# A change to a kernel

A Trainium2 kernel in raw Bass. Each change is traced through the code before it is run; then its result is given, and at the end why.

## The inputs

The reference program's inputs, by name, type and shape:

~~~text
x: float32 [6250, 256]
src: int32 [106250]
dst: int32 [106250]
edge_attr_2: float32 [106250, 2]
L0_gnn_W_forward: float32 [64, 256]
L0_gnn_W_reverse: float32 [64, 256]
L0_gnn_attn_forward: float32 [1, 4, 64]
L0_ffn_W_gat: float32 [256, 16]
L0_ffn_att_src: float32 [4, 4]
L0_ffn_att_dst: float32 [4, 4]
L0_ffn_b_gat: float32 [16]
L0_ffn_ln_gamma: float32 [16]
L0_ffn_ln_beta: float32 [16]
L0_ffn_W1: float32 [4, 256, 512]
L0_ffn_b1: float32 [4, 512]
L0_ffn_W2: float32 [4, 512, 256]
L0_ffn_b2: float32 [4, 256]
L0_ffn_edge_index: int32 [2, 131072]
L1_gnn_W: float32 [256, 256]
L1_gnn_b: float32 [256]
L1_gnn_bn_w: float32 [256]
L1_gnn_bn_b: float32 [256]
L1_ffn_router_w1: float32 [256, 128]
L1_ffn_router_b1: float32 [128]
L1_ffn_router_w2: float32 [128, 6]
L1_ffn_router_b2: float32 [6]
L1_ffn_expert_w1: float32 [6, 256, 256]
L1_ffn_expert_b1: float32 [6, 256]
L1_ffn_expert_w2: float32 [6, 256, 256]
L1_ffn_expert_b2: float32 [6, 256]
L1_ffn_expert_w3: float32 [6, 256, 256]
L1_ffn_expert_b3: float32 [6, 256]
~~~

## The kernel

This version passes the check below. Parts that the changes do not touch are left out, as marked.

~~~python
import concourse.bass as bass
from concourse import mybir
from contextlib import ExitStack
F32 = mybir.dt.float32
I32 = mybir.dt.int32
ALU = mybir.AluOpType
ACT = mybir.ActivationFunctionType
AX = mybir.AxisListType
RED = bass.bass_isa.ReduceOp
P = 128
N = 6250
D = 256
KD = D // P
NB = 50
VB = N // P
VR = N - VB * P
T = 8
GE = P * T
E1 = 106250
G1 = 104
E2 = 131072 + N
G2 = 136
H = 4
OF = 64
MC = OF + H
AC = H * OF + H
W = 2 * P
EX0 = 4
HB = NB // 2
SC = EX0 * H + H
F0 = 512
M0 = F0 // P
# ... lines 33 to 38 stand in the diff
    def __call__(self, ins):
        self.mark(ins)
        self.eng.wait_ge(self.sem, self.base + self.n)
    def mark(self, ins):
        ins.then_inc(self.sem, 1)
        self.n += 1
def at(i, k=1):
    return bass.ds(i * k, k)
# ... lines 47 to 58 stand in the diff
        st = m.sb("st", [P, NB, 6])
        t0 = m.sb("t0", [P, NB])
        t1 = m.sb("t1", [P, NB])
        stats_in = m.sem("stats_in")
        step = m.sem("step")
        var_ready = m.sem("var_ready")
        std_ready = m.sem("std_ready")
        block = stack.enter_context(nc.Block())
        @block.vector
        def _(dve):
            with dve.Fori(0, NB) as n:
                nc.vector.bn_stats(st[:, at(n), :], X[:, at(n), :]).then_inc(stats_in, 1)
# ... lines 71 to 76 left out
            nc.vector.tensor_scalar(t0[:, :], t0[:, :], 1.0 / D, LN_EPS, ALU.mult, ALU.add).then_inc(var_ready, 1)
# ... lines 78 to 82 left out
        def _(act):
            act.wait_ge(var_ready, 1)
            nc.scalar.activation(t1[:, :], t0[:, :], ACT.Sqrt).then_inc(std_ready, 1)
def normalize_project(nc, prefix, X, rstd, nmr, ident, wproj, ncol, table, tcol, keep, parts, k0,
                      HT):
    with ExitStack() as stack:
# ... lines 89 to 91 left out
        rows = [m.sb(f"rows{s}", [P, tcol]) for s in range(2)]
# ... lines 93 to 102 left out
        block = stack.enter_context(nc.Block())
# ... lines 104 to 140 left out
        def _(dve):
# ... lines 142 to 144 left out
            with dve.Fori(0, HB) as i:
                for s in range(2):
# ... lines 147 to 155 left out
                    nc.vector.tensor_copy(rows[s][:, :], psO[s][:, 0:tcol]).then_inc(rows_ready, 1)
        @block.sync
        def _(sp):
            for s in range(2):
                sp.sem_inc(stored[s], 16)
            with sp.Fori(0, HB) as i:
                for s in range(2):
                    n = i * 2 + s
                    sp.wait_ge(rows_ready, n + 3)
                    sp.dma_start(table[at(n, P), :], rows[s][:, :]).then_inc(stored[s], 16)
            for s in range(2):
                sp.wait_ge(stored[s], 16 * (HB + 1))
def gates(nc, prefix, S, GT, ex, tri):
    with ExitStack() as stack:
# ... lines 170 to 173 left out
        top = m.sb("top", [P, NB])
        d = m.sb("d", [P, NB, ex])
        step = m.sem("step")
        d_ready = m.sem("d_ready")
        exp_ready = m.sem("exp_ready")
        block = stack.enter_context(nc.Block())
        wide = [P, NB, ex, ex]
        @block.vector
        def _(dve):
# ... lines 183 to 186 left out
            nc.vector.tensor_tensor(d[:, :, :], S[:, :, :], top[:, :].unsqueeze(2).to_broadcast([P, NB, ex]),
                                    ALU.subtract).then_inc(d_ready, 1)
# ... lines 189 to 196 left out
            link(nc.vector.tensor_reduce(top[:, :], GT[:, :, :], AX.X, ALU.add))
            link(nc.vector.reciprocal(top[:, :], top[:, :]))
            link(nc.vector.tensor_tensor(GT[:, :, :], GT[:, :, :],
                                         top[:, :].unsqueeze(2).to_broadcast([P, NB, ex]), ALU.mult))
        @block.scalar
# ... lines 202 to 377 stand in the diff
        loaded = m.sem("loaded")
        step = m.sem("step")
        big_ready = m.sem("big_ready")
        all_ready = m.sem("all_ready")
        block = stack.enter_context(nc.Block())
        @block.sync
        def _(sp):
            sp.dma_start(attr[:, :, :], attr_in.rearrange("p (e c) -> p e c", c=2)).then_inc(loaded, 16)
# ... lines 386 to 391 stand in the diff
            nc.vector.tensor_reduce(big[:, 2 * H:], attr[:, :, :].rearrange("p e c -> p c e"), AX.X, ALU.max,
                                    apply_absolute_value=True).then_inc(big_ready, 1)
            dve.wait_ge(all_ready, 1)
            link(nc.vector.tensor_tensor(t0[:, :, :], all_big[:, 0:2 * H].rearrange("p (a h) -> p a h", a=2),
                                         all_big[:, 2 * H:].unsqueeze(2).to_broadcast([P, 2, H]), ALU.mult))
            link(nc.vector.tensor_tensor(shift[:, :], t0[:, 0, :], t0[:, 1, :], ALU.add))
        @block.gpsimd
# ... lines 399 to 416 stand in the diff
            link = Steps(dve, step)
# ... lines 418 to 427 stand in the diff
            for hd in range(H):
                link.mark(nc.vector.tensor_tensor(ACC[:, :, hd * OF:(hd + 1) * OF], ACC[:, :, hd * OF:(hd + 1) * OF],
# ... lines 430 to 443 stand in the diff
        top = m.sb("top", [P, H])
        all_top = m.sb("all_top", [P, H])
        t0 = m.sb("t0", [P, NB, H])
        rows = m.sb("rows", [P, NB, 2 * H])
        step = m.sem("step")
        top_ready = m.sem("top_ready")
        all_ready = m.sem("all_ready")
        rows_ready = m.sem("rows_ready")
        stored = m.sem("stored")
        block = stack.enter_context(nc.Block())
        @block.vector
        def _(dve):
            link = Steps(dve, step)
            nc.vector.tensor_reduce(top[:, :], keep[:, :, 0:H].rearrange("p n c -> p c n"), AX.X,
                                    ALU.max).then_inc(top_ready, 1)
            dve.wait_ge(all_ready, 1)
            link(nc.vector.tensor_tensor(t0[:, :, :], keep[:, :, H:2 * H],
                                         all_top[:, :].unsqueeze(1).to_broadcast([P, NB, H]), ALU.add))
            nc.vector.tensor_copy(rows[:, :, 0:H], keep[:, :, H:2 * H]).then_inc(rows_ready, 1)
# ... lines 463 to 465 left out
        def _(pool):
            pool.wait_ge(top_ready, 1)
            nc.gpsimd.partition_all_reduce(all_top[:, :], top[:, :], P, RED.max).then_inc(all_ready, 1)
        @block.sync
        def _(sp):
            sp.wait_ge(rows_ready, 2)
            sp.dma_start(table_dst.rearrange("(n p) c -> p n c", p=P), rows[:, :, :]).then_inc(stored, 16)
            sp.wait_ge(stored, 16)
def routing_graph(nc, prefix, table_src, table_dst, src_in, dst_in, AGG):
    with ExitStack() as stack:
        m = Mem(nc, stack, prefix)
        V = EX0 * H
        src = m.sb("src", [P, (G2 + 2) * T], I32)
        dst = m.sb("dst", [P, (G2 + 2) * T], I32)
# ... lines 480 to 482 left out
        iotai = m.sb("iotai", [P, W], I32)
        iota = m.sb("iota", [P, W])
        stage = [[m.sb(f"stage{s}{e}", [P, T], I32) for e in range(2)] for s in range(2)]
        rows = [m.sb(f"rows{s}", [P, T, V + H]) for s in range(2)]
        rowd = [m.sb(f"rowd{s}", [P, T, 2 * H]) for s in range(2)]
        hot = [m.sb(f"hot{s}", [P, T, W]) for s in range(2)]
        hoth = m.sb("hoth", [P, T, HB])
        sco = m.sb("sco", [P, T, H])
        sc2 = m.sb("sc2", [P, T, H])
        val = m.sb("val", [P, T, SC])
        wide = [m.sb(f"wide{s}", [P, T, HB, SC]) for s in range(2)]
        zero = m.sb("zero", [P, HB * SC])
        sums = m.ps("sums", [P, 2, 512])
        loaded = m.sem("loaded")
        iota_done = m.sem("iota_done")
        step = m.sem("step")
        staged = m.sem("staged")
        landed = [m.sem(f"landed{s}") for s in range(2)]
        rows_used = m.sem("rows_used")
        gathering = m.sem("gathering")
        scores_ready = m.sem("scores_ready")
        weights_ready = m.sem("weights_ready")
        zero_ready = m.sem("zero_ready")
        wide_ready = m.sem("wide_ready")
        summed = m.sem("summed")
        copied = m.sem("copied")
        block = stack.enter_context(nc.Block())
        @block.sync
        def _(sp):
            sp.dma_start(src[:, :], src_in).then_inc(loaded, 16)
            sp.dma_start(dst[:, :], dst_in).then_inc(loaded, 16)
# ... lines 514 to 545 left out
            def put(s, at_columns):
                for k, of in enumerate((src, dst)):
                    nc.vector.tensor_scalar(stage[s][k][:, :], of[:, at_columns], N - 1, 0,
                                            ALU.min, ALU.max).then_inc(staged, 1)
# ... lines 550 to 593 left out
        def _(act):
            def group(n, peeled):
                act.wait_ge(scores_ready, n + 1)
                if not peeled:
                    act.wait_ge(wide_ready, n)
                nc.scalar.activation(val[:, :, V:], sc2[:, :, :], ACT.Exp).then_inc(weights_ready, 1)
            group(0, True)
            with act.Fori(1, G2) as n:
                group(n, False)
# ... lines 603 to 621 left out
def routing_scores(nc, prefix, AGG, b_gat, gamma, beta, S):
    with ExitStack() as stack:
        m = Mem(nc, stack, prefix)
        V = EX0 * H
# ... lines 626 to 628 left out
        rec = m.sb("rec", [P, NB, H])
        t0 = m.sb("t0", [P, NB])
        t1 = m.sb("t1", [P, NB])
        step = m.sem("step")
        var_ready = m.sem("var_ready")
        std_ready = m.sem("std_ready")
        block = stack.enter_context(nc.Block())
# ... lines 636 to 659 left out
        def _(act):
            act.wait_ge(var_ready, 1)
            nc.scalar.activation(t1[:, :], t0[:, :], ACT.Sqrt).then_inc(std_ready, 1)
def experts(nc, prefix, X, HT, GT, ex, sizes, weights, biases, out_bias, funcs, out_dram):
    with ExitStack() as stack:
        m = Mem(nc, stack, prefix)
        L = len(sizes)
# ... lines 667 to 671 left out
        order = [(l, e - l) for e in range(ex + L) for l in reversed(range(L + 1)) if 0 <= e - l < ex]
# ... lines 673 to 683 left out
        block = stack.enter_context(nc.Block())
# ... lines 685 to 748 left out
            def _(sp):
                with sp.Fori(0, VB // 2) as i:
                    sp.wait_ge(y_added, i * (2 * ex) + (2 * ex + 4))
                    sp.dma_start(out_dram[at(i, W), :].rearrange("(b p) d -> p b d", p=P),
                                 X[:, at(i, 2), :]).then_inc(stored, 16)
                sp.wait_ge(y_added, (VB // 2 + 1) * (2 * ex) + 4)
                sp.dma_start(out_dram[VB * P:N, :], X[0:VR, VB, :]).then_inc(stored, 16)
                sp.wait_ge(stored, 16 * (VB // 2 + 1))
# ... lines 757 to 760 left out
        top = m.sb("top", [P, NB])
# ... lines 762 to 767 left out
        step = m.sem("step")
        d_ready = m.sem("d_ready")
        exp_ready = m.sem("exp_ready")
        block = stack.enter_context(nc.Block())
# ... lines 772 to 794 left out
        def _(act):
            act.sem_inc(hid_ready, 2)
            def pair(n, s):
                act.wait_ge(made, n + 1)
                act.wait_ge(logits_ready, n + 1)
                nc.scalar.activation(hid[s][:, :], psH[s][:, :], ACT.Relu, bias=b1[:, 0:1]).then_inc(hid_ready, 1)
            groups(act, pair)
            act.wait_ge(d_ready, 1)
            nc.scalar.activation(LG[:, :, :], LG[:, :, :], ACT.Exp).then_inc(exp_ready, 1)
# ... lines 804 to 827 left out
        block = stack.enter_context(nc.Block())
        @block.scalar
        def _(act):
            with act.Fori(0, NB) as n:
                nc.scalar.activation(ACC[:, at(n), :], X[:, at(n), :], ACT.Identity, bias=nmr[:, at(n)],
                                     scale=rstd[:, at(n)]).then_inc(ready, 1)
        @block.sync
        def _(sp):
            with sp.Fori(0, HB) as i:
                sp.wait_ge(ready, i * 2 + 2)
                sp.dma_start(table[at(i, W), :].rearrange("(b p) d -> p b d", p=P),
                             ACC[:, at(i, 2), :]).then_inc(stored, 16)
            sp.wait_ge(stored, 16 * HB)
# ... lines 841 to 843 left out
        rows = [m.sb(f"rows{s}", [P, D]) for s in range(2)]
# ... lines 845 to 858 left out
        step = m.sem("step")
# ... lines 860 to 864 left out
        added = m.sem("added")
        block = stack.enter_context(nc.Block())
# ... lines 867 to 958 left out
        loaded = m.sem("loaded")
        block = stack.enter_context(nc.Block())
        @block.sync
        def _(sp):
            for to, of in pairs:
                sp.dma_start(to, of).then_inc(loaded, 16)
            sp.wait_ge(loaded, 16 * len(pairs))
def constants(nc, prefix, ident, ACC, tri, ex):
    with ExitStack() as stack:
# ... lines 968 to 971 left out
        block = stack.enter_context(nc.Block())
        @block.gpsimd
        def _(pool):
            nc.gpsimd.memset(ident[:, :], 0.0).then_inc(zeroed, 1)
            pool.wait_ge(zeroed, 1)
            nc.gpsimd.affine_select(out=ident[:, :], in_=ident[:, :], compare_op=ALU.not_equal, fill=1.0,
                                    base=0, pattern=[[-1, P]], channel_multiplier=1).then_inc(ident_done, 1)
        @block.vector
        def _(dve):
            nc.vector.memset(ACC[:, :, :], 0.0)
            nc.vector.memset(tri[:, :, :], 0.0).then_inc(tri_zeroed, 1)
            dve.wait_ge(tri_zeroed, 1)
            for i in range(1, ex):
                nc.vector.memset(tri[:, i, 0:i], 1.0)
def score_columns(nc, prefix, wf, attn, wproj, wgat, att, wg):
    with ExitStack() as stack:
        m = Mem(nc, stack, prefix)
        V = EX0 * H
        prod = m.sb("prod", [P, KD, 2, V])
        psA = m.ps("psA", [P, 2, KD, H])
        made = m.sem("made")
        step = m.sem("step")
        block = stack.enter_context(nc.Block())
        @block.tensor
        def _(pe):
            for a in range(2):
                for k in range(KD):
                    last = nc.tensor.matmul(psA[:, a, k, :], wf[:, a, k * P:(k + 1) * P], attn[:, :],
                                            start=True, stop=True)
            last.then_inc(made, 1)
        @block.vector
        def _(dve):
# ... lines 1004 to 1007 left out
            dve.wait_ge(step, 2)
# ... lines 1009 to 1015 left out
def gnn_ffn(nc, x_in, src1, dst1, first1, attr, w_msg, w_rows, attn_t, w_gat, att, b_gat, gamma, beta,
            e0_w1, e0_b1, e0_w2, e0_b2, src2, dst2, w_gin, b_gin, bn_w, bn_b, r_w1, r_b1, r_w2, r_b2,
            e1_w1, e1_b1, e1_w2, e1_b2, e1_w3, e1_b3, out):
    V = EX0 * H
    t_msg = nc.dram_tensor("t_msg", [NB * P, 2 * MC], F32).ap()
    t_src = nc.dram_tensor("t_src", [NB * P, V + H], F32).ap()
    t_dst = nc.dram_tensor("t_dst", [NB * P, 2 * H], F32).ap()
    t_row = nc.dram_tensor("t_row", [NB * P, D], F32).ap()
    with ExitStack() as whole:
        g = Mem(nc, whole, "all")
        X = g.sb("X", [P, NB, D])
        rstd = g.sb("rstd", [P, NB])
        nmr = g.sb("nmr", [P, NB])
# ... lines 1029 to 1034 stand in the diff
            wproj = a.sb("wproj", [P, KD, 2 * MC])
# ... lines 1036 to 1047 stand in the diff
                    (wgat[:, :, :], w_gat), (att_b[:, :, :], att.partition_broadcast(P)),
                ])
# ... lines 1050 to 1058 stand in the diff
            S = a.sb("S", [P, NB, EX0])
            GT = a.sb("GT", [P, NB, EX0])
            layernorm_stats(nc, "ln1", X, rstd, nmr)
            with ExitStack() as part:
                q = Mem(nc, part, "rout")
                keep = q.sb("keep", [P, NB, 2 * H])
# ... lines 1065 to 1077 left out
            load(nc, "load2", [(w1[:, :, :, :], e0_w1), (w2[:, :, :, :], e0_w2), (b1[:, :, :], e0_b1),
                               (b2[:, :, :], e0_b2.partition_broadcast(P))])
            experts(nc, "ex0", X, HT, GT, EX0, [M0], [w1, w2], [b1], b2, [ACT.Gelu], None)
        with ExitStack() as layer:
            a = Mem(nc, layer, "l1g")
# ... lines 1083 to 1089 stand in the diff
            load(nc, "load3", [(wgin[:, :, :], w_gin)] + [
                (vec[k][:, :], v) for k, v in enumerate((b_gin, bn_w, bn_b))])
            batch_normalized(nc, "bn", X, ACC, HT, ident, wgin, *vec)
        with ExitStack() as layer:
            a = Mem(nc, layer, "l1f")
            HT = a.sb("HT", [P, KD, NB * P])
# ... lines 1096 to 1116 left out
def transpose_normalized(nc, prefix, X, rstd, nmr, ident, HT):
    with ExitStack() as stack:
# ... lines 1119 to 1124 left out
        block = stack.enter_context(nc.Block())
        @block.scalar
        def _(act):
            with act.Fori(0, HB) as i:
                for s in range(2):
                    n = i * 2 + s
                    act.wait_ge(h_turned, n + 1)
                    nc.scalar.activation(h[s][:, :], X[:, at(n), :], ACT.Identity, bias=nmr[:, at(n)],
                                         scale=rstd[:, at(n)]).then_inc(h_ready, 1)
# ... lines 1134 to 1145 left out
        def _(dve):
            dve.sem_inc(HT_ready, 2)
            with dve.Fori(0, HB) as i:
                for s in range(2):
                    n = i * 2 + s
                    dve.wait_ge(h_turned, n + 3)
                    nc.vector.tensor_copy(HT[:, :, at(n, P)], psT[s][:, :, :]).then_inc(HT_ready, 1)
# ... lines 1153 to 1166 left out
    src, dst = i["src"], i["dst"]
    wf, wr = i["L0_gnn_W_forward"], i["L0_gnn_W_reverse"]
    gap = np.zeros((D, H), wf.dtype)
# ... lines 1170 to 1204 left out
~~~

## The check

Each version is built for the chip and then run in the instruction-level simulator with its race detector on. The run must end, and the outputs must be finite and agree with the reference within bounds. A version can fail by a data race, a semaphore race, a deadlock, NaN or inf, wrong values, a read of memory that it has not written, or a refusal by the build. The simulator fills memory that was never written with NaN and refuses most reads of bytes that still belong to an earlier tile. The race detector takes semaphore waits and drains, with what follows from them, as order. Queue order serves between TensorE's matmuls and transposes, except in the row-tile case below; on another engine it does not order a compute instruction's write after an earlier compute instruction's read, whatever the distance. It also counts as data races, when nothing orders them, two engines on one PSUM bank and 32-partition quadrant, reads included; two matmuls from different row tiles of one tiling mode into one bank and quadrant; and two Pool instructions in which different Q7 cores both read or both write the same 16 partitions, the cores being counted from each operand's start partition. A wait on an engine's compute instruction covers its earlier compute instructions. Most reads of SBUF or PSUM bytes last written under another tensor's name are refused, padding included.

## Change 1, to the kernel above

~~~diff
--- before.py
+++ after.py
@@ -33,6 +33,7 @@
 EX1 = 6
 LN_EPS = 1e-5
 NEG = -3.0e38
+FAR = 40.0
 class Steps:
     def __init__(self, eng, sem, base=0):
         self.eng, self.sem, self.base, self.n = eng, sem, base, 0
@@ -47,12 +48,18 @@
 class Mem:
     def __init__(self, nc, stack, prefix):
         self.nc, self.stack, self.prefix = nc, stack, prefix
+        self.sems = []
+        stack.callback(self.free_sems)
+    def free_sems(self):
+        if self.sems:
+            self.nc.clear_and_free_semaphores(self.sems)
     def sb(self, name, shape, dt=F32):
         return self.stack.enter_context(self.nc.sbuf_tensor(f"{self.prefix}_{name}", shape, dt))
     def ps(self, name, shape):
         return self.stack.enter_context(self.nc.psum_tensor(f"{self.prefix}_{name}", shape, F32))
     def sem(self, name):
-        return self.stack.enter_context(self.nc.semaphore(f"{self.prefix}_{name}"))
+        self.sems.append(self.nc.alloc_semaphore(f"{self.prefix}_{name}"))
+        return self.sems[-1]
 def layernorm_stats(nc, prefix, X, rstd, nmr):
     with ExitStack() as stack:
         m = Mem(nc, stack, prefix)
@@ -202,176 +209,335 @@
         def _(act):
             act.wait_ge(d_ready, 1)
             nc.scalar.activation(d[:, :, :], d[:, :, :], ACT.Exp).then_inc(exp_ready, 1)
-def sorted_graph(nc, prefix, table, row, src_in, dst_in, first_in, body_columns, ACC, weigh):
-    with ExitStack() as stack:
-        m = Mem(nc, stack, prefix)
-        C = body_columns
-        src = m.sb("src", [P, (G1 + 2) * T], I32)
+def wait(eng, sem, n):
+    if not (isinstance(n, int) and n <= 0):
+        eng.wait_ge(sem, n)
+def when(eng, flag, body):
+    if flag is None:
+        body()
+    else:
+        set_ = eng.value_load(flag[0:1, 0:1], min_val=0, max_val=1)
+        with eng.If(set_ > 0):
+            body()
+def pairs(eng, count, body):
+    for s in range(2):
+        body(s, s)
+    with eng.Fori(1, count // 2) as i:
+        for s in range(2):
+            body(i * 2 + s, s)
+class Graph:
+    def __init__(self, m):
+        self.src = m.sb("src", [P, (G1 + 2) * T], I32)
+        self.rel = m.sb("rel", [P, G1 * T])
+        self.first = m.sb("first", [P, G1])
+        self.base = m.sb("base", [P, G1], I32)
+        self.off = m.sb("off", [P, G1])
+        self.stray = m.sb("stray", [P, 1], I32)
+        self.iota = m.sb("iota", [P, W])
+        self.diff = m.sb("diff", [P, W])
+def read_graph(nc, prefix, gr, src_in, dst_in, first_in):
+    with ExitStack() as stack:
+        m = Mem(nc, stack, prefix)
         dst = m.sb("dst", [P, G1 * T], I32)
-        rel = m.sb("rel", [P, G1 * T])
         first = m.sb("first", [P, G1], I32)
-        base = m.sb("base", [P, G1], I32)
         basef = m.sb("basef", [P, G1])
-        iota = m.sb("iota", [P, W])
         iotai = m.sb("iotai", [P, W], I32)
+        diffi = m.sb("diffi", [P, W], I32)
+        out0 = m.sb("out0", [P, G1 * T])
+        out1 = m.sb("out1", [P, G1 * T])
+        some = m.sb("some", [P, 1])
+        any_ = m.sb("any", [P, 1])
+        loaded = m.sem("loaded")
+        iota_done = m.sem("iota_done")
+        step = m.sem("step")
+        some_ready = m.sem("some_ready")
+        any_ready = m.sem("any_ready")
+        block = stack.enter_context(nc.Block())
+        @block.sync
+        def _(sp):
+            sp.dma_start(dst[:, :], dst_in).then_inc(loaded, 16)
+            sp.dma_start(first[:, :], first_in.partition_broadcast(P)).then_inc(loaded, 16)
+            sp.dma_start(gr.src[:, :], src_in).then_inc(loaded, 16)
+        @block.gpsimd
+        def _(pool):
+            nc.gpsimd.iota(iotai[:, :], pattern=[[1, W]], base=0, channel_multiplier=0).then_inc(iota_done, 1)
+            nc.gpsimd.iota(diffi[:, :], pattern=[[1, W]], base=0, channel_multiplier=-1).then_inc(iota_done, 1)
+            pool.wait_ge(some_ready, 1)
+            nc.gpsimd.partition_all_reduce(any_[:, :], some[:, :], P, RED.max).then_inc(any_ready, 1)
+        @block.vector
+        def _(dve):
+            dve.wait_ge(loaded, 48)
+            dve.wait_ge(iota_done, 2)
+            link = Steps(dve, step)
+            link.mark(nc.vector.tensor_copy(gr.iota[:, :], iotai[:, :]))
+            link.mark(nc.vector.tensor_copy(gr.diff[:, :], diffi[:, :]))
+            link.mark(nc.vector.tensor_copy(gr.first[:, :], first[:, :]))
+            link(nc.vector.tensor_single_scalar(gr.base[:, :], first[:, :], 7, ALU.arith_shift_right))
+            link(nc.vector.tensor_scalar(gr.base[:, :], gr.base[:, :], VB, 0, ALU.min, ALU.max))
+            link(nc.vector.tensor_scalar(basef[:, :], gr.base[:, :], float(P), None, ALU.mult))
+            link(nc.vector.tensor_tensor(gr.off[:, :], gr.first[:, :], basef[:, :], ALU.subtract))
+            link(nc.vector.tensor_tensor(gr.rel[:, :].rearrange("p (g t) -> p g t", t=T),
+                                         dst[:, :].rearrange("p (g t) -> p g t", t=T),
+                                         gr.first[:, :].unsqueeze(2).to_broadcast([P, G1, T]), ALU.subtract))
+            link(nc.vector.tensor_scalar(out0[:, :], gr.rel[:, :], 0.0, None, ALU.is_lt))
+            link(nc.vector.scalar_tensor_tensor(out1[:, :], gr.rel[:, :], float(P), out0[:, :], ALU.is_ge, ALU.add))
+            link(nc.vector.scalar_tensor_tensor(out0[:, :], dst[:, :], 0.0, out1[:, :], ALU.is_ge, ALU.mult))
+            nc.vector.tensor_reduce(some[:, :], out0[:, :], AX.X, ALU.max).then_inc(some_ready, 1)
+            dve.wait_ge(any_ready, 1)
+            link(nc.vector.tensor_copy(gr.stray[:, :], any_[:, :]))
+class Weigh:
+    def __init__(self, attr, shift, smax):
+        self.attr, self.shift, self.smax = attr, shift, smax
+def sorted_graph(nc, prefix, table, row, gr, C, ACC, weigh, flag=None):
+    with ExitStack() as stack:
+        m = Mem(nc, stack, prefix)
         stage = [m.sb(f"stage{s}", [P, T], I32) for s in range(2)]
         rows = [m.sb(f"rows{s}", [P, T, row]) for s in range(2)]
-        hot = [m.sb(f"hot{s}", [P, T, W]) for s in range(2)]
-        sums = [m.ps(f"sums{s}", [P, 2, 512]) for s in range(2)]
+        hot = [m.sb(f"hot{s}", [P, T, P]) for s in range(2)]
+        move = [m.sb(f"move{s}", [P, W]) for s in range(2)]
+        wsum = [m.sb(f"wsum{s}", [P, C]) for s in range(2)]
+        psW = [m.ps(f"psW{s}", [P, 512]) for s in range(2)]
+        psB = [m.ps(f"psB{s}", [P, 2, 512]) for s in range(2)]
         if weigh:
-            attr_in, shift, smax = weigh
-            attr = m.sb("attr", [P, G1 * T, 2])
             val = [m.sb(f"val{s}", [P, T, C]) for s in range(2)]
             prod = m.sb("prod", [P, T, 2, MC])
             msg = m.sb("msg", [P, T, MC])
             sco = m.sb("sco", [P, T, H])
         else:
             val = rows
-        loaded = m.sem("loaded")
-        iota_done = m.sem("iota_done")
         step = m.sem("step")
         src_staged = m.sem("src_staged")
+        gathering = m.sem("gathering")
         landed = [m.sem(f"landed{s}") for s in range(2)]
         rows_used = m.sem("rows_used")
-        gathering = m.sem("gathering")
         hot_ready = m.sem("hot_ready")
+        move_ready = m.sem("move_ready")
         scores_ready = m.sem("scores_ready")
         weights_ready = m.sem("weights_ready")
         val_ready = m.sem("val_ready")
         summed = m.sem("summed")
+        wsum_ready = m.sem("wsum_ready")
+        moved = m.sem("moved")
         added = m.sem("added")
         block = stack.enter_context(nc.Block())
-        @block.sync
-        def _(sp):
-            sp.dma_start(src[:, :], src_in).then_inc(loaded, 16)
-            sp.dma_start(dst[:, :], dst_in).then_inc(loaded, 16)
-            sp.dma_start(first[:, :], first_in.partition_broadcast(P)).then_inc(loaded, 16)
-            if weigh:
-                sp.dma_start(attr[:, :, :], attr_in.rearrange("p (e c) -> p e c", c=2)).then_inc(loaded, 16)
         @block.gpsimd
         def _(pool):
-            nc.gpsimd.iota(iotai[:, :], pattern=[[1, W]], base=0, channel_multiplier=0).then_inc(iota_done, 1)
-            def gather(i, s, peeled):
-                n = i * 2 + s
+            def gather(n, s):
                 pool.wait_ge(src_staged, n + 1)
-                if not peeled:
-                    pool.wait_ge(rows_used if weigh else summed, n - 1)
+                wait(pool, rows_used if weigh else summed, n - 1)
                 pool.sem_inc(gathering, 1)
                 for t in range(T):
                     pool.indirect_dma_start(
                         out=rows[s][:, t, :], out_offset=None, in_=table,
                         in_offset=bass.IndirectOffsetOnAxis(ap=stage[s][:, t:t + 1], axis=0),
                     ).then_inc(landed[s], 16)
-            for s in range(2):
-                gather(0, s, True)
-            with pool.Fori(1, G1 // 2) as i:
-                for s in range(2):
-                    gather(i, s, False)
-        @block.vector
-        def _(dve):
-            dve.wait_ge(loaded, 64 if weigh else 48)
-            dve.wait_ge(iota_done, 1)
-            link = Steps(dve, step)
-            link(nc.vector.tensor_single_scalar(base[:, :], first[:, :], 7, ALU.arith_shift_right))
-            link(nc.vector.tensor_scalar(base[:, :], base[:, :], VB, 0, ALU.min, ALU.max))
-            link(nc.vector.tensor_scalar(basef[:, :], base[:, :], float(P), None, ALU.mult))
-            link(nc.vector.tensor_tensor(rel[:, :].rearrange("p (g t) -> p g t", t=T),
-                                         dst[:, :].rearrange("p (g t) -> p g t", t=T),
-                                         basef[:, :].unsqueeze(2).to_broadcast([P, G1, T]), ALU.subtract))
-            link(nc.vector.tensor_copy(iota[:, :], iotai[:, :]))
-            if weigh:
-                link(nc.vector.memset(smax[:, :, :], NEG))
-            setup = link.n
-            for s in range(2):
-                nc.vector.tensor_scalar(stage[s][:, :], src[:, s * T:(s + 1) * T], N - 1, 0,
+            when(pool, flag, lambda: pairs(pool, G1, gather))
+        @block.vector
+        def _(dve):
+            def put(n, s):
+                nc.vector.tensor_scalar(stage[s][:, :], gr.src[:, at(n, T)], N - 1, 0,
                                         ALU.min, ALU.max).then_inc(src_staged, 1)
-            LINKS = 3 if weigh else 0
             def add_sums(n, s):
-                b = dve.value_load(base[0:1, at(n)], min_val=0, max_val=VB)
-                dve.wait_ge(summed, n + 1)
-                if not (isinstance(n, int) and n == 0):
-                    dve.wait_ge(added, n)
+                b = dve.value_load(gr.base[0:1, at(n)], min_val=0, max_val=VB)
+                dve.wait_ge(moved, n + 1)
+                wait(dve, added, n)
                 nc.vector.tensor_tensor(ACC[:, bass.ds(b, 2), :], ACC[:, bass.ds(b, 2), :],
-                                        sums[s][:, :, 0:C], ALU.add).then_inc(added, 1)
-            def group(i, s, peeled):
-                n = i * 2 + s
-                link = Steps(dve, step, setup + n * LINKS)
-                if not peeled:
-                    dve.wait_ge(summed, n - 1)
-                nc.vector.tensor_tensor(hot[s][:, :, :], iota[:, :].unsqueeze(1).to_broadcast([P, T, W]),
-                                        rel[:, at(n, T)].unsqueeze(2).to_broadcast([P, T, W]),
+                                        psB[s][:, :, 0:C], ALU.add).then_inc(added, 1)
+            STEPS = 3 if weigh else 0
+            def group(n, s):
+                link = Steps(dve, step, n * STEPS)
+                wait(dve, summed, n - 1)
+                nc.vector.tensor_tensor(hot[s][:, :, :], gr.iota[:, 0:P].unsqueeze(1).to_broadcast([P, T, P]),
+                                        gr.rel[:, at(n, T)].unsqueeze(2).to_broadcast([P, T, P]),
                                         ALU.is_equal).then_inc(hot_ready, 1)
-                dve.wait_ge(landed[s], i * 16 * T + 16 * T)
-                nc.vector.tensor_scalar(stage[s][:, :], src[:, at(n + 2, T)], N - 1, 0,
-                                        ALU.min, ALU.max).then_inc(src_staged, 1)
+                wait(dve, moved, n - 1)
+                nc.vector.tensor_scalar(move[s][:, :], gr.diff[:, :], gr.off[:, at(n)], None,
+                                        ALU.is_equal).then_inc(move_ready, 1)
+                if not (isinstance(n, int) and n < 2):
+                    add_sums(n - 2, s)
+                dve.wait_ge(landed[s], (n - s) * (8 * T) + 16 * T)
+                put(n + 2, s)
                 if weigh:
                     nc.vector.tensor_tensor(prod[:, :, :, :],
                                             rows[s][:, :, :].rearrange("p t (a c) -> p t a c", a=2),
-                                            attr[:, at(n, T), :].unsqueeze(3).to_broadcast([P, T, 2, MC]),
+                                            weigh.attr[:, at(n, T), :].unsqueeze(3).to_broadcast([P, T, 2, MC]),
                                             ALU.mult).then_inc(rows_used, 1)
                     dve.wait_ge(rows_used, n + 1)
+                    wait(dve, val_ready, n)
                     link(nc.vector.tensor_tensor(msg[:, :, :], prod[:, :, 0, :], prod[:, :, 1, :], ALU.add))
                     nsc = msg[:, :, OF:MC]
-                    link.mark(nc.vector.tensor_tensor(smax[:, :, :], smax[:, :, :], nsc, ALU.max))
+                    link.mark(nc.vector.tensor_tensor(weigh.smax[:, :, :], weigh.smax[:, :, :], nsc, ALU.max))
                     link(nc.vector.scalar_tensor_tensor(sco[:, :, :], nsc, 0.2, nsc, ALU.mult, ALU.max))
-                    assert link.n == LINKS
+                    assert link.n == STEPS
                     nc.vector.tensor_tensor(sco[:, :, :], sco[:, :, :],
-                                            shift[:, :].unsqueeze(1).to_broadcast([P, T, H]),
+                                            weigh.shift[:, :].unsqueeze(1).to_broadcast([P, T, H]),
                                             ALU.subtract).then_inc(scores_ready, 1)
-                if not (peeled and s == 0):
-                    add_sums(n - 1, 1 - s)
-                if weigh:
                     dve.wait_ge(weights_ready, n + 1)
                     for hd in range(H):
                         last = nc.vector.tensor_tensor(
                             val[s][:, :, hd * OF:(hd + 1) * OF], msg[:, :, 0:OF],
                             val[s][:, :, H * OF + hd:H * OF + hd + 1].to_broadcast([P, T, OF]), ALU.mult)
                     last.then_inc(val_ready, 1)
-            for s in range(2):
-                group(0, s, True)
-            with dve.Fori(1, G1 // 2) as i:
-                for s in range(2):
-                    group(i, s, False)
-            add_sums(G1 - 1, 1)
-        if weigh:
-            @block.scalar
-            def _(act):
-                def group(i, s, peeled):
-                    n = i * 2 + s
+            def body():
+                for s in range(2):
+                    put(s, s)
+                pairs(dve, G1, group)
+                for n in (G1 - 2, G1 - 1):
+                    add_sums(n, n % 2)
+            when(dve, flag, body)
+        @block.scalar
+        def _(act):
+            def take_window(n, s):
+                act.wait_ge(summed, n + 1)
+                wait(act, moved, n - 1)
+                nc.scalar.activation(wsum[s][:, :], psW[s][:, 0:C], ACT.Copy).then_inc(wsum_ready, 1)
+            def group(n, s):
+                if weigh:
                     act.wait_ge(scores_ready, n + 1)
-                    if not peeled:
-                        act.wait_ge(summed, n - 1)
+                    wait(act, summed, n - 1)
                     nc.scalar.activation(val[s][:, :, H * OF:C], sco[:, :, :], ACT.Exp).then_inc(weights_ready, 1)
-                for s in range(2):
-                    group(0, s, True)
-                with act.Fori(1, G1 // 2) as i:
-                    for s in range(2):
-                        group(i, s, False)
+                if not (isinstance(n, int) and n < 1):
+                    take_window(n - 1, 1 - s)
+            def body():
+                pairs(act, G1, group)
+                take_window(G1 - 1, 1)
+            when(act, flag, body)
         @block.tensor
         def _(pe):
-            def group(i, s, peeled):
-                n = i * 2 + s
+            def onto_blocks(n, s):
+                pe.wait_ge(wsum_ready, n + 1)
+                pe.wait_ge(move_ready, n + 1)
+                wait(pe, added, n - 1)
+                for half in range(2):
+                    last = nc.tensor.matmul(psB[s][:, half, 0:C], move[s][:, half * P:(half + 1) * P], wsum[s][:, :],
+                                            start=True, stop=True)
+                last.then_inc(moved, 1)
+            def group(n, s):
                 pe.wait_ge(hot_ready, n + 1)
                 if weigh:
                     pe.wait_ge(val_ready, n + 1)
                 else:
-                    pe.wait_ge(landed[s], i * 16 * T + 16 * T)
-                if not peeled:
-                    pe.wait_ge(added, n - 1)
-                for half in range(2):
+                    pe.wait_ge(landed[s], (n - s) * (8 * T) + 16 * T)
+                wait(pe, wsum_ready, n - 1)
+                for t in range(T):
+                    last = nc.tensor.matmul(psW[s][:, 0:C], hot[s][:, t, :], val[s][:, t, :],
+                                            start=(t == 0), stop=(t == T - 1))
+                last.then_inc(summed, 1)
+                if not (isinstance(n, int) and n < 1):
+                    onto_blocks(n - 1, 1 - s)
+            def body():
+                pairs(pe, G1, group)
+                onto_blocks(G1 - 1, 1)
+            when(pe, flag, body)
+def stray_edges(nc, prefix, table, row, gr, C, ACC, weigh, flag):
+    with ExitStack() as stack:
+        m = Mem(nc, stack, prefix)
+        stage = m.sb("stage", [P, T], I32)
+        rows = m.sb("rows", [P, T, row])
+        hot = m.sb("hot", [P, T, W])
+        d = m.sb("d", [P, T])
+        inside = m.sb("inside", [P, T])
+        node = m.sb("node", [P, T])
+        psB = m.ps("psB", [P, 2, 512])
+        if weigh:
+            val = m.sb("val", [P, T, C])
+            prod = m.sb("prod", [P, T, 2, MC])
+            msg = m.sb("msg", [P, T, MC])
+            sco = m.sb("sco", [P, T, H])
+        else:
+            val = rows
+        step = m.sem("step")
+        staged = m.sem("staged")
+        gathering = m.sem("gathering")
+        landed = m.sem("landed")
+        scores_ready = m.sem("scores_ready")
+        weights_ready = m.sem("weights_ready")
+        hot_ready = m.sem("hot_ready")
+        summed = m.sem("summed")
+        rows_seen = m.sem("rows_seen")
+        block = stack.enter_context(nc.Block())
+        STEPS = 5 + (3 + H if weigh else 0) + HB * 2
+        @block.gpsimd
+        def _(pool):
+            def body():
+                with pool.Fori(0, G1) as g:
+                    pool.wait_ge(staged, g + 1)
+                    pool.sem_inc(gathering, 1)
                     for t in range(T):
-                        last = nc.tensor.matmul(sums[s][:, half, 0:C], hot[s][:, t, half * P:(half + 1) * P],
-                                                val[s][:, t, :], start=(t == 0), stop=(t == T - 1))
-                last.then_inc(summed, 1)
-            for s in range(2):
-                group(0, s, True)
-            with pe.Fori(1, G1 // 2) as i:
-                for s in range(2):
-                    group(i, s, False)
-def attention_bound(nc, prefix, keep, attr_in, shift):
-    with ExitStack() as stack:
-        m = Mem(nc, stack, prefix)
-        attr = m.sb("attr", [P, G1 * T, 2])
+                        pool.indirect_dma_start(
+                            out=rows[:, t, :], out_offset=None, in_=table,
+                            in_offset=bass.IndirectOffsetOnAxis(ap=stage[:, t:t + 1], axis=0),
+                        ).then_inc(landed, 16)
+            when(pool, flag, body)
+        @block.vector
+        def _(dve):
+            def body():
+                with dve.Fori(0, G1) as g:
+                    nc.vector.tensor_scalar(stage[:, :], gr.src[:, at(g, T)], N - 1, 0,
+                                            ALU.min, ALU.max).then_inc(staged, 1)
+                    link = Steps(dve, step, g * STEPS)
+                    rel = gr.rel[:, at(g, T)]
+                    link(nc.vector.tensor_scalar(d[:, :], rel, gr.first[:, at(g)], None, ALU.add))
+                    link(nc.vector.tensor_scalar(inside[:, :], rel, float(P), None, ALU.is_lt))
+                    link(nc.vector.scalar_tensor_tensor(inside[:, :], rel, 0.0, inside[:, :], ALU.is_ge, ALU.mult))
+                    link(nc.vector.scalar_tensor_tensor(inside[:, :], d[:, :], 1.0, inside[:, :], ALU.add, ALU.mult))
+                    link.mark(nc.vector.tensor_tensor(node[:, :], d[:, :], inside[:, :], ALU.subtract))
+                    if weigh:
+                        dve.wait_ge(landed, g * (16 * T) + 16 * T)
+                        link(nc.vector.tensor_tensor(prod[:, :, :, :],
+                                                     rows[:, :, :].rearrange("p t (a c) -> p t a c", a=2),
+                                                     weigh.attr[:, at(g, T), :].unsqueeze(3).to_broadcast([P, T, 2, MC]),
+                                                     ALU.mult))
+                        link(nc.vector.tensor_tensor(msg[:, :, :], prod[:, :, 0, :], prod[:, :, 1, :], ALU.add))
+                        nsc = msg[:, :, OF:MC]
+                        link(nc.vector.scalar_tensor_tensor(sco[:, :, :], nsc, 0.2, nsc, ALU.mult, ALU.max))
+                        nc.vector.tensor_tensor(sco[:, :, :], sco[:, :, :],
+                                                weigh.shift[:, :].unsqueeze(1).to_broadcast([P, T, H]),
+                                                ALU.subtract).then_inc(scores_ready, 1)
+                        dve.wait_ge(weights_ready, g + 1)
+                        for hd in range(H):
+                            link.mark(nc.vector.tensor_tensor(
+                                val[:, :, hd * OF:(hd + 1) * OF], msg[:, :, 0:OF],
+                                val[:, :, H * OF + hd:H * OF + hd + 1].to_broadcast([P, T, OF]), ALU.mult))
+                    fixed = link.n
+                    with dve.Fori(0, HB) as b:
+                        link = Steps(dve, step, g * STEPS + b * 2 + fixed)
+                        dve.wait_ge(step, link.base)
+                        nc.vector.tensor_tensor(hot[:, :, :], gr.iota[:, :].unsqueeze(1).to_broadcast([P, T, W]),
+                                                node[:, :].unsqueeze(2).to_broadcast([P, T, W]),
+                                                ALU.is_equal).then_inc(hot_ready, 1)
+                        dve.wait_ge(hot_ready, g * HB + b + 1)
+                        link.mark(nc.vector.tensor_scalar(node[:, :], node[:, :], float(-W), None, ALU.add))
+                        dve.wait_ge(summed, g * HB + b + 1)
+                        link.mark(nc.vector.tensor_tensor(ACC[:, at(b, 2), :], ACC[:, at(b, 2), :],
+                                                          psB[:, :, 0:C], ALU.add))
+            when(dve, flag, body)
+        if weigh:
+            @block.scalar
+            def _(act):
+                def body():
+                    with act.Fori(0, G1) as g:
+                        act.wait_ge(scores_ready, g + 1)
+                        nc.scalar.activation(val[:, :, H * OF:C], sco[:, :, :], ACT.Exp).then_inc(weights_ready, 1)
+                when(act, flag, body)
+        @block.tensor
+        def _(pe):
+            def body():
+                with pe.Fori(0, G1) as g:
+                    if not weigh:
+                        pe.wait_ge(landed, g * (16 * T) + 16 * T)
+                        pe.sem_inc(rows_seen, 1)
+                    with pe.Fori(0, HB) as b:
+                        pe.wait_ge(hot_ready, g * HB + b + 1)
+                        for half in range(2):
+                            for t in range(T):
+                                last = nc.tensor.matmul(psB[:, half, 0:C], hot[:, t, half * P:(half + 1) * P],
+                                                        val[:, t, :], start=(t == 0), stop=(t == T - 1))
+                        last.then_inc(summed, 1)
+            when(pe, flag, body)
+def attention_bound(nc, prefix, keep, attr_in, attr, shift, smax):
+    with ExitStack() as stack:
+        m = Mem(nc, stack, prefix)
         big = m.sb("big", [P, 2 * H + 2])
         all_big = m.sb("all_big", [P, 2 * H + 2])
         t0 = m.sb("t0", [P, 2, H])
@@ -386,6 +552,7 @@
         @block.vector
         def _(dve):
             link = Steps(dve, step)
+            link(nc.vector.memset(smax[:, :, :], NEG))
             nc.vector.tensor_reduce(big[:, 0:2 * H], keep[:, :, :].rearrange("p n c -> p c n"), AX.X, ALU.max,
                                     apply_absolute_value=True).then_inc(big_ready, 1)
             dve.wait_ge(loaded, 16)
@@ -399,18 +566,16 @@
         def _(pool):
             pool.wait_ge(big_ready, 2)
             nc.gpsimd.partition_all_reduce(all_big[:, :], big[:, :], P, RED.max).then_inc(all_ready, 1)
-def attention_finish(nc, prefix, X, ACC, shift, smax):
+def attention_gap(nc, prefix, gr, shift, smax, gap, again, again_stray):
     with ExitStack() as stack:
         m = Mem(nc, stack, prefix)
         top = m.sb("top", [P, H])
         all_top = m.sb("all_top", [P, H])
-        eps = m.sb("eps", [P, H])
-        rec = m.sb("rec", [P, NB, H])
+        far = m.sb("far", [P, H])
+        most = m.sb("most", [P, 1])
         step = m.sem("step")
         top_ready = m.sem("top_ready")
         all_ready = m.sem("all_ready")
-        gap_ready = m.sem("gap_ready")
-        eps_ready = m.sem("eps_ready")
         block = stack.enter_context(nc.Block())
         @block.vector
         def _(dve):
@@ -418,10 +583,39 @@
             nc.vector.tensor_reduce(top[:, :], smax[:, :, :].rearrange("p t h -> p h t"), AX.X,
                                     ALU.max).then_inc(top_ready, 1)
             dve.wait_ge(all_ready, 1)
-            link(nc.vector.scalar_tensor_tensor(eps[:, :], all_top[:, :], 0.2, all_top[:, :], ALU.mult, ALU.max))
-            nc.vector.tensor_tensor(eps[:, :], eps[:, :], shift[:, :], ALU.subtract).then_inc(gap_ready, 1)
+            link(nc.vector.scalar_tensor_tensor(top[:, :], all_top[:, :], 0.2, all_top[:, :], ALU.mult, ALU.max))
+            link(nc.vector.tensor_tensor(gap[:, :], top[:, :], shift[:, :], ALU.subtract))
+            link(nc.vector.tensor_scalar(far[:, :], gap[:, :], -FAR, None, ALU.is_lt))
+            link(nc.vector.tensor_reduce(most[:, :], far[:, :], AX.X, ALU.max))
+            link(nc.vector.tensor_copy(again[:, :], most[:, :]))
+            link(nc.vector.tensor_tensor(again_stray[:, :], most[:, :], gr.stray[:, :], ALU.mult))
+            link(nc.vector.scalar_tensor_tensor(far[:, :], gap[:, :], most[:, 0:1], shift[:, :], ALU.mult, ALU.add))
+            link(nc.vector.tensor_copy(shift[:, :], far[:, :]))
+            link(nc.vector.tensor_scalar(far[:, :], gap[:, :], most[:, 0:1], None, ALU.mult))
+            link(nc.vector.tensor_tensor(gap[:, :], gap[:, :], far[:, :], ALU.subtract))
+        @block.gpsimd
+        def _(pool):
+            pool.wait_ge(top_ready, 1)
+            nc.gpsimd.partition_all_reduce(all_top[:, :], top[:, :], P, RED.max).then_inc(all_ready, 1)
+def zero_sums(nc, prefix, ACC, flag):
+    with ExitStack() as stack:
+        block = stack.enter_context(nc.Block())
+        @block.vector
+        def _(dve):
+            when(dve, flag, lambda: nc.vector.memset(ACC[:, :, :], 0.0))
+def attention_finish(nc, prefix, X, ACC, gap):
+    with ExitStack() as stack:
+        m = Mem(nc, stack, prefix)
+        eps = m.sb("eps", [P, H])
+        rec = m.sb("rec", [P, NB, H])
+        step = m.sem("step")
+        eps_ready = m.sem("eps_ready")
+        block = stack.enter_context(nc.Block())
+        @block.vector
+        def _(dve):
+            link = Steps(dve, step)
             dve.wait_ge(eps_ready, 1)
-            link(nc.vector.tensor_scalar(eps[:, :], eps[:, :], 1e-10, 1e-37, ALU.mult, ALU.max))
+            link(nc.vector.tensor_scalar(eps[:, :], eps[:, :], 1e-10, None, ALU.mult))
             link(nc.vector.tensor_tensor(rec[:, :, :], ACC[:, :, H * OF:AC],
                                          eps[:, :].unsqueeze(1).to_broadcast([P, NB, H]), ALU.add))
             link(nc.vector.reciprocal(rec[:, :, :], rec[:, :, :]))
@@ -430,14 +624,9 @@
                                                   rec[:, :, hd:hd + 1].to_broadcast([P, NB, OF]), ALU.mult))
             dve.wait_ge(step, link.n)
             link(nc.vector.tensor_tensor(X[:, :, :], X[:, :, :], ACC[:, :, 0:D], ALU.add))
-        @block.gpsimd
-        def _(pool):
-            pool.wait_ge(top_ready, 1)
-            nc.gpsimd.partition_all_reduce(all_top[:, :], top[:, :], P, RED.max).then_inc(all_ready, 1)
         @block.scalar
         def _(act):
-            act.wait_ge(gap_ready, 1)
-            nc.scalar.activation(eps[:, :], eps[:, :], ACT.Exp).then_inc(eps_ready, 1)
+            nc.scalar.activation(eps[:, :], gap[:, :], ACT.Exp).then_inc(eps_ready, 1)
 def routing_tables(nc, prefix, keep, table_dst):
     with ExitStack() as stack:
         m = Mem(nc, stack, prefix)
@@ -1029,6 +1218,7 @@
         ident = g.sb("ident", [P, P])
         tri = g.sb("tri", [P, EX1, EX1])
         wg = g.sb("wg", [P, KD, V + 2 * H])
+        gr = Graph(g)
         with ExitStack() as layer:
             a = Mem(nc, layer, "l0g")
             ACC = a.sb("ACC", [P, NB, AC])
@@ -1036,12 +1226,17 @@
             keep = a.sb("keep", [P, NB, 2 * H])
             shift = a.sb("shift", [P, H])
             smax = a.sb("smax", [P, T, H])
+            gap = a.sb("gap", [P, H])
+            again = a.sb("again", [P, 1], I32)
+            again_stray = a.sb("again_stray", [P, 1], I32)
+            factors = a.sb("factors", [P, G1 * T, 2])
             with ExitStack() as first:
                 f = Mem(nc, first, "prep")
                 wf = f.sb("wf", [OF, 2, D])
                 attn = f.sb("attn", [OF, H])
                 wgat = f.sb("wgat", [P, KD, V])
                 att_b = f.sb("att", [P, 2, V])
+                read_graph(nc, "graph", gr, src1, dst1, first1)
                 constants(nc, "const", ident, ACC, tri, EX1)
                 load(nc, "load0", [
                     (X[:, :, :], x_in), (wproj[:, :, :], w_msg), (wf[:, :, :], w_rows), (attn[:, :], attn_t),
@@ -1050,9 +1245,15 @@
                 score_columns(nc, "scols", wf, attn, wproj, wgat, att_b, wg)
             layernorm_stats(nc, "ln0", X, rstd, nmr)
             normalize_project(nc, "proj0", X, rstd, nmr, ident, wproj, 2 * MC, t_msg, 2 * MC, keep, 2, OF, None)
-            attention_bound(nc, "bound", keep, attr, shift)
-            sorted_graph(nc, "att", t_msg, 2 * MC, src1, dst1, first1, AC, ACC, (attr, shift, smax))
-            attention_finish(nc, "attfin", X, ACC, shift, smax)
+            attention_bound(nc, "bound", keep, attr, factors, shift, smax)
+            weigh = Weigh(factors, shift, smax)
+            sorted_graph(nc, "att", t_msg, 2 * MC, gr, AC, ACC, weigh)
+            stray_edges(nc, "attst", t_msg, 2 * MC, gr, AC, ACC, weigh, gr.stray)
+            attention_gap(nc, "gap", gr, shift, smax, gap, again, again_stray)
+            zero_sums(nc, "zsums", ACC, again)
+            sorted_graph(nc, "atta", t_msg, 2 * MC, gr, AC, ACC, weigh, again)
+            stray_edges(nc, "attsta", t_msg, 2 * MC, gr, AC, ACC, weigh, again_stray)
+            attention_finish(nc, "attfin", X, ACC, gap)
         with ExitStack() as layer:
             a = Mem(nc, layer, "l0f")
             HT = a.sb("HT", [P, KD, NB * P])
@@ -1083,7 +1284,8 @@
             ACC = a.sb("ACC", [P, NB, D])
             layernorm_stats(nc, "ln2", X, rstd, nmr)
             normalize(nc, "norm", X, rstd, nmr, ACC, t_row)
-            sorted_graph(nc, "gin", t_row, D, src1, dst1, first1, D, ACC, None)
+            sorted_graph(nc, "gin", t_row, D, gr, D, ACC, None)
+            stray_edges(nc, "ginst", t_row, D, gr, D, ACC, None, gr.stray)
             HT = a.sb("HT", [P, KD, NB * P])
             wgin = a.sb("w", [P, KD, D])
             vec = [a.sb(f"vec{k}", [P, KD]) for k in range(3)]
~~~

### Trace

1. Inventory, in diff order.
 - `FAR = 40.0`.
 - `Mem` collects semaphores and frees them together in a stack callback.
 - New helpers: `wait`, `when`, `pairs`.
 - `Graph` holds src, rel, first, base, off, stray, iota and diff for the whole kernel. `read_graph` fills them.
 - `sorted_graph`: `hot` shrinks to [P,T,P]. New are `move`, `wsum`, `psW` (2 × 1 bank) and `psB` (2 × 2 banks), semaphores `move_ready`, `wsum_ready`, `moved`, and an optional flag.
 - `stray_edges` is a new flagged pass.
 - `attention_bound` loads `factors` and sets `smax`.
 - `attention_gap`, `zero_sums` and `attention_finish` replace the old finish.
 - `gnn_ffn` wires these together.

2. `Mem`. Could semaphores be cleared while a block still uses them? `stack.callback(self.free_sems)` is registered in the constructor, and `nc.Block()` is entered later on the same stack, so unwinding leaves the block first. `g` and `a` hold no semaphores and `if self.sems` skips them. What the clear emits is not printed. The printed order puts it outside every wait.

3. `read_graph`. Three DMAs raise `loaded` to 48, the full total, and the vector side waits 48. Two iotas raise `iota_done` to 2, also waited in full. `base`, `basef`, `off`, `rel`, `out0` and `out1` are each linked before the next read. The three marked copies are covered by the wait of the first `link`, at 4. `stray` is copied after `any_ready` and linked. Every `Graph` buffer is written in full here, before any reader: `src` by DMA over all 106·8 columns, `iota` and `diff` over W. No new read meets unwritten bytes.

4. Is the two-stage sum right? `hot` selects j = dst − first in 0..127, so `psW[j]` sums node first + j. `diffi` has `channel_multiplier=-1`, hence diff[j,i] = i − j, and `move` is 1 at i = j + off. The second matmul gives psB[i] = wsum[i − off]. For first = 6249: base 48, off 105, i at most 232, so 256 columns hold it, and blocks 48 and 49 exist (NB = 50). Edges outside the window are what `stray` flags: dst ≥ 0 and rel < 0 or ≥ 128. None is dropped.

5. `sorted_graph` order, trips n = 0, 1, 2, 50, 103. The tensor engine issues group 0, group 1, onto 0, group 2, onto 1, ending with onto 103.
 - `psW[s]`: group 50 waits `wsum_ready` ≥ 49, so window 48 has been copied out.
 - `psB[s]`: onto 50 waits `added` ≥ 49, so add 48 is done.
 - `wsum[s]`: window 50 waits `moved` ≥ 49, so onto 48 is done.
 - `move[s]`: group 50 waits `moved` ≥ 49, the same.
 - `hot[s]`: `summed` ≥ 49.
 Six banks are used. ScalarE reads one `psW` bank while TensorE writes the other, and each `psB` half is a bank of its own. No bank × quadrant is shared without a wait.

6. Do these waits form a cycle? Vector group n needs `moved` ≥ n − 1, which is onto n − 2. That is issued after tensor group n − 1 and needs window n − 2, issued in ScalarE group n − 1 after Exp n − 1. Exp n − 1 needs scores from vector group n − 1, already issued. `added` ≥ n − 3 comes from vector group n − 2. Group 103 needs `moved` 102, from onto 101, issued after tensor group 102. Of the tail adds, 102 follows onto 102, and 103 follows `take_window(G1 - 1, 1)` and `onto_blocks(G1 - 1, 1)`. The chain always points to earlier trips; no cycle.

7. Single-buffered tiles in the weighted path. `msg` is rewritten after `val_ready` ≥ n, which covers the earlier `smax` read too. `prod` is rewritten after the linked `msg` add. `sco` is rewritten after `weights_ready` ≥ n. Exp's write to `val[s]` waits `summed` ≥ n − 1 against the matmuls. Its `scores_ready` wait covers the vector reads of trip n − 2, since those come earlier on that engine. `smax` is marked, and the next trip's first link waits past that mark. STEPS = 3 matches three increments.

8. Gathers. `landed[s]` ≥ (n − s)·64 + 128: n = 2 gives 256, n = 103 gives 6656 = 52·128. Gather n + 2 waits for a stage written after the vector engine's `landed` wait. In the unweighted case it also waits `summed` ≥ n + 1, so tensor group n has passed its own `landed` wait. A later increment cannot satisfy either wait early. `put(n + 2)` ends at column 848 = 106·8, inside `src`.

9. Flags. `value_load(flag[0:1, 0:1])` reads `stray`, `again` or `again_stray`, int32 values of 0 or 1 written by linked copies in earlier blocks. All engines of a pass test the same word, so they take the same branch. `load`'s parameter `pairs` shadows the new helper only inside `load`. Whether the builder takes a value load on each engine is not printed; the Trainium skill does not say.

10. `stray_edges`, if taken. Fixed steps are 5 + 3 + 4 = 12, and STEPS = 62 = 12 + 25·2. Each inner trip starts with `dve.wait_ge(step, link.base)`, covering the previous `ACC` add. The next `hot_ready`, which TensorE needs, is therefore after the `psB` read. `hot` is rewritten after `summed`. Unweighted, `stage` is rewritten after `summed`, which follows TensorE's `landed` wait. At g = 103, `landed` is 13312. Nothing overlaps. `node` drops by 256 per trip, so block pair b matches nodes 256b to 256b + 255.

11. `attention_gap` and finish. All updates are linked; `top` is rewritten after `all_ready`. If any head's gap is below −40, shift becomes shift + gap, gap becomes 0, and `ACC` is zeroed and rebuilt. Otherwise eps ≥ 1e-10·e^−40 ≈ 4e-28, a normal fp32 number, so dropping the 1e-37 floor leaves no zero divisor. `smax` now gets its NEG in `attention_bound`, linked before the first pass.

12. Space. `Graph` adds about 10 KB throughout. In the attention layer the visible large tiles (X 51200, ACC 52000, val 16640, rows 8704, hot 8192, factors 6656 and smaller) come to roughly 167 KB of 208. The last expert layer's tiles are left out, so its total cannot be formed.

13. Weighing. No printed line leads to a race, stuck wait, unwritten read or wrong sum. The riskiest new access is the `psW` → `wsum` → `psB` relay across three engines. Lines `wait(pe, wsum_ready, n - 1)`, `wait(act, moved, n - 1)` and `wait(pe, added, n - 1)` close it. What remains is unseen: space in the last layer and the builder's view of the grouped clear. The forecast is a pass.

Verdict before the run: it passes the check (chance of passing: 77 in 100).

### Result

The version failed with a semaphore race.

~~~text
SemaphoreRace: DVE (I-115) increments semaphore 102:const_tri_zeroed from 0 to 1 but is not ordered after Pool (I-103), which cleared it: on hardware the increment may land before that and be discarded.
~~~

## Trying a fix

The message names two instructions: DVE I-115 raises semaphore 102, now `const_tri_zeroed`, from 0 to 1, and Pool I-103 cleared that semaphore earlier without being ordered before it. `read_graph` runs directly before `constants`. When its stack unwinds, its block closes first and `free_sems` then calls `clear_and_free_semaphores`. The number returns to the pool, and `constants` takes it. On the vector side `constants` has only `memset` calls before the increment on `tri`, and no wait on Pool. The vector engine may therefore increment before Pool's clear, which erases the count. The change's callback set this off. A repair must make every engine wait for Pool after the clear. `free_sems` is the one place that serves every `Mem`, so all later reuses are mended too.

~~~diff
--- before.py
+++ after.py
@@ -54,4 +54,5 @@
         if self.sems:
             self.nc.clear_and_free_semaphores(self.sems)
+            self.nc.all_engine_barrier()
     def sb(self, name, shape, dt=F32):
         return self.stack.enter_context(self.nc.sbuf_tensor(f"{self.prefix}_{name}", shape, dt))
~~~

The added barrier follows each grouped clear, so the DVE increment of semaphore 102 comes after Pool's clear, and the same holds at every later stack. The clear stays after the block's end. No semaphore of `Mem` and no tile is added. Risks are the barrier call, which no printed line uses, and faults that this early stop hid: flagged branches and waits inside nested loops. A pass is somewhat likelier than not. Chance of passing: 68 in 100.

The patched version passed the check.

The run confirms that the added barrier gives the reused semaphore numbers the order they lacked on the paths that it took, and that the rest of the change passes this check with it; the patched version was not run on a chip. It cures the fault and keeps the grouped clear. The sentence above that a repair "must make every engine wait for Pool" asks for more than the rule: only an engine that uses a reused number needs the order, and the barrier is the simple way to give it to all. It gives up any overlap of the clear with the next block's first work on other engines, at each `Mem` that owns semaphores. No other printed place clears semaphores.

## Why change 1 failed

An increment of a reused semaphore must be ordered after its clear. The rule comes from the message; the Trainium skill's big-picture page agrees that engines run in parallel and synchronise only through semaphores. Before the change, no earlier printed `Mem` had released semaphores ahead of `constants`. Later stacks did release theirs, through the exit of `nc.semaphore`, and that version passed; what that exit emits is not printed.

A run on a chip could hang: a lost increment leaves `dve.wait_ge(tri_zeroed, 1)` waiting for ever (not run). The `memset` of `ACC` ahead of it on the vector engine gives no order against Pool.

The trace in hindsight. Step 2 went wrong. It asked only "Could semaphores be cleared while a block still uses them?" and closed with "The printed order puts it outside every wait." That looks backward, at the old block. A clear after the block exit is itself work on an engine; the diff shows which block follows, and the printed kernel shows that its vector side has no wait on Pool before the increment. Whether the call itself orders the other engines after the clear is not printed, so the trace could have named this risk but not settled it; the message settles it. Step 13 named "the builder's view of the grouped clear" as a remainder without following it, and its "No printed line leads to a race" was false.

Step 9 has a harmless slip: `again_stray` is written by a linked `tensor_tensor` multiply, not by a copy. Steps 5 and 6, on the relay across three engines, hold, and the patched version passed with that relay unchanged.

To carry over. When a change clears and frees semaphores between blocks, take each later block that can reuse a number and look for an order from the clear to the first increment on each engine that raises it, not only from the old waits to the clear.
